# Key and value projections paired on TensorE: interleaved row-half matmuls, a reordered schedule and matching PSUM bank bookkeeping

A Trainium2 kernel in raw Bass, reviewed for correctness before it was run.

## The reference

~~~python
import numpy as np
import jax
import jax.numpy as jnp
def _softmax(x, axis=-1):
    return jax.nn.softmax(x, axis=axis)
def _gelu(x):
    return jax.nn.gelu(x, approximate=True)
def _silu(x):
    return jax.nn.silu(x)
def _sigmoid(x):
    return jax.nn.sigmoid(x)
def _layernorm(x, axis=-1, eps=1e-05):
    m = jnp.mean(x, axis=axis, keepdims=True)
    v = jnp.var(x, axis=axis, keepdims=True)
    return (x - m) / jnp.sqrt(v + eps)
def _scatter_add(tgt, idx, src, axis=0):
    return tgt.at[idx].add(src)
def _segment_sum(src, seg, n):
    return jax.ops.segment_sum(src, seg, n)
kernel_name = 'mk_macaron_d1_jaxref_r2_a0cfcf'
def setup_inputs(seed: int=0):
    np.random.seed(seed)
    _w = jnp.asarray
    def _L0_attn_setup():
        import jax, jax.numpy as jnp
        import numpy as np
        import math
        B, T, E = (1, 1024, 512)
        H = 16
        D = E // H
        L = 64
        key = jax.random.key(seed)
        ks = jax.random.split(key, 7)
        s = lambda fan: 1.0 / math.sqrt(fan)
        return {'hidden_states': jax.random.normal(ks[0], (B, T, E), dtype=jnp.float32), 'Wq': jax.random.normal(ks[1], (E, E), dtype=jnp.float32) * s(E), 'Wk_down': jax.random.normal(ks[2], (L, E), dtype=jnp.float32) * s(E), 'Wv_down': jax.random.normal(ks[3], (L, E), dtype=jnp.float32) * s(E), 'q_to_latent': jax.random.normal(ks[4], (H, D, L), dtype=jnp.float32) * s(D), 'v_up': jax.random.normal(ks[5], (H, L, D), dtype=jnp.float32) * s(L), 'Wout': jax.random.normal(ks[6], (E, E), dtype=jnp.float32) * s(E)}
    _L0_attn_in = _L0_attn_setup()
    def _L0_ffn_setup():
        import jax, jax.numpy as jnp
        import numpy as np
        CAPACITY_RATIO = 0.75
        key = jax.random.key(seed)
        k1, k2, k3 = jax.random.split(key, 3)
        B, L, D = (4, 4096, 512)
        x = jax.random.normal(k1, (B, L, D), dtype=jnp.float32)
        w_router = jax.random.normal(k2, (D,), dtype=jnp.float32) * 0.02
        w_block = jax.random.normal(k3, (D, D), dtype=jnp.float32) * 0.02
        return {'x': x, 'w_router': w_router, 'w_block': w_block}
    _L0_ffn_in = _L0_ffn_setup()
    _d = {'L0_attn_hidden_states': _L0_attn_in['hidden_states'], 'L0_attn_Wq': _L0_attn_in['Wq'], 'L0_attn_Wk_down': _L0_attn_in['Wk_down'], 'L0_attn_Wv_down': _L0_attn_in['Wv_down'], 'L0_attn_q_to_latent': _L0_attn_in['q_to_latent'], 'L0_attn_v_up': _L0_attn_in['v_up'], 'L0_attn_Wout': _L0_attn_in['Wout'], 'L0_ffn_w_router': _L0_ffn_in['w_router'], 'L0_ffn_w_block': _L0_ffn_in['w_block']}
    _x0 = _d['L0_attn_hidden_states']
    _d['L0_attn_hidden_states'] = jax.random.normal(jax.random.fold_in(jax.random.key(seed), 1), (8, 1024, 512), dtype=_x0.dtype)
    del _x0
    return _d
def reference(L0_attn_hidden_states, L0_attn_Wq, L0_attn_Wk_down, L0_attn_Wv_down, L0_attn_q_to_latent, L0_attn_v_up, L0_attn_Wout, L0_ffn_w_router, L0_ffn_w_block):
    def _L0_attn_ref(hidden_states, Wq, Wk_down, Wv_down, q_to_latent, v_up, Wout):
        import jax, jax.numpy as jnp
        import numpy as np
        import math
        B, T, E = (1, 1024, 512)
        H = 16
        D = E // H
        L = 64
        b, t, e = hidden_states.shape
        h, d, l = q_to_latent.shape
        Q = (hidden_states @ Wq.T).reshape(b, t, h, d)
        latent_k = hidden_states @ Wk_down.T
        latent_v = hidden_states @ Wv_down.T
        q_lat = jnp.einsum('bthd,hdl->bthl', Q, q_to_latent)
        logits = jnp.einsum('bthl,bsl->bhts', q_lat, latent_k) / math.sqrt(l)
        causal = jnp.tril(jnp.ones((t, t), dtype=bool))
        logits = jnp.where(causal[None, None], logits, jnp.float32(-1e+30))
        attn = jax.nn.softmax(logits, axis=-1)
        ctx_lat = jnp.einsum('bhts,bsl->bhtl', attn, latent_v)
        heads = jnp.einsum('bhtl,hld->bthd', ctx_lat, v_up)
        out = heads.reshape(b, t, h * d) @ Wout.T
        return out
    def _L0_ffn_ref(x, w_router, w_block):
        import jax, jax.numpy as jnp
        import numpy as np
        CAPACITY_RATIO = 0.75
        B, L, D = x.shape
        k = max(1, int(L * CAPACITY_RATIO))
        scores = jnp.einsum('bld,d->bl', x, w_router)
        _, top_idx = jax.lax.top_k(scores, k)
        selected = jnp.take_along_axis(x, top_idx[:, :, None], axis=1)
        processed = jax.nn.gelu(jnp.einsum('bkd,de->bke', selected, w_block))
        batch_idx = jnp.arange(B)[:, None]
        out = x.at[batch_idx, top_idx].set(processed)
        return out
    x = L0_attn_hidden_states
    x = x + 0.5 * _L0_ffn_ref(_layernorm(x, axis=-1), L0_ffn_w_router, L0_ffn_w_block)
    x = x + _L0_attn_ref(_layernorm(x, axis=-1), L0_attn_Wq, L0_attn_Wk_down, L0_attn_Wv_down, L0_attn_q_to_latent, L0_attn_v_up, L0_attn_Wout)
    x = x + 0.5 * _L0_ffn_ref(_layernorm(x, axis=-1), L0_ffn_w_router, L0_ffn_w_block)
    return x
_drawn_inputs = setup_inputs
def setup_inputs(seed=0):
    import zlib
    import numpy as np
    out = dict(_drawn_inputs(seed))
    spreads = {}
    factors = {}
    for name, (base, spread) in spreads.items():
        noise = np.random.default_rng([zlib.crc32(name.encode()), seed]).standard_normal(out[name].shape)
        drawn = base * np.exp(spread * noise) if base else spread * noise
        out[name] = jnp.asarray(drawn.astype(out[name].dtype))
    for name, factor in factors.items():
        out[name] = (out[name] * factor).astype(out[name].dtype)
    return out
~~~

## The kernel before

This version passed the check below.

Parts that the change does not touch are left out, as marked.

~~~python
from contextlib import ExitStack
import concourse.bass as bass
from concourse import mybir
F32 = mybir.dt.float32
F32R = mybir.dt.float32r
BF16 = mybir.dt.bfloat16
ACT = mybir.ActivationFunctionType
ALU = mybir.AluOpType
AX_X = mybir.AxisListType.X
P = 128
BANK = 512
EPS = 1e-5
CAPACITY = 0.75
FAR = -1e30
B, T, E, L, DH = 8, 1024, 512, 64, 32
HD = E
NT, NK, NQ, HQ, NC = T // P, E // P, HD // P, P // DH, T // BANK
TC = NT // NC
KEEP = max(1, int(T * CAPACITY))
SCALE = float(L) ** -0.5
SLOTS = 4
class Once:
# ... lines 23 to 34 left out
SCORES = [[(1, 0)], [(1, 1)], [(1, 2)], [(1, 3)], [(1, 4)], [(1, 5), (1, 7)], [(1, 6), (0, 2)], [(0, 0)], [(0, 1), (0, 3)]]
MAXIMA = [[(7, 0)], [(6, 0)], [(5, 0)], [(4, 0)], [(7, 1)], [(6, 1), (4, 1)], [(5, 1), (1, 0)], [(3, 0)], [(2, 0), (0, 0)]]
ADDED = [[(1, 0)], [(1, 1)], [(1, 2)], [(1, 3)], [(1, 4)], [(1, 5), (1, 7)], [(1, 6)], [(0, 0), (0, 2)], [(0, 1), (0, 3)]]
UNITS = len(SCORES)
LAST = {1: 6, 0: 8}
LAST_TILE = {1: 6, 0: 3}
UNIT_OF = {seg: u for u, segs in enumerate(SCORES) for seg in segs}
def score_parts(u):
    at, out = 0, []
    for c, j in SCORES[u]:
        out.append((c, j, at, width(c, j)))
        at += width(c, j)
    assert at == BANK
    return out
def max_parts(u):
    at, out = 0, []
    for i, n in MAXIMA[u]:
        out.append((i, n, at, key_width(i, n)))
        at += key_width(i, n)
    assert at == BANK
    return out
def weave(main, extra, first, last):
    out, at = [], 0
    for n, chunk in enumerate(main):
        out += chunk
        upto = len(extra) * min(max(n + 1 - first, 0), last - first) // (last - first)
# ... lines 61 to 67 left out
def program_order():
# ... lines 69 to 72 left out
    def dot(f, b, i):
        return [("SD", f, b, i)] + ([("SM", f, b, i // TC)] if i % TC == TC - 1 else [])
    def layer(f, b, i):
        return [("F", f, b, i), ("G", f, b, i)]
    def summed(b, i):
        return [("CB", 0, b, i)] + stats(1, b, i)
    def opening():
        out = []
        for c in range(NC):
            for i in range(TC * c, TC * (c + 1)):
                out += stats(0, 0, i)
            out += scales(0, 0, c)
        out += [("NO", 0, 0, 0), ("NO", 0, 0, 1)]
        for i in range(NT):
            out += [("T", 0, 0, i)] + ([("NO", 0, 0, i + 2)] if i + 2 < NT else []) + dot(0, 0, i)
            out += [("WS", 0)] if i == TC else [("SC", 0, 0, 0)] if i == 5 else []
        out += [("SC", 0, 0, 1)]
        for i in range(TC):
            out += layer(0, 0, i) + [("RT", 0, 0, 2 * i), ("RT", 0, 0, 2 * i + 1)]
            out += [("WS", 1), ("WS", 2), ("WS", 3)] if i == 1 else []
        out += [("RF", 0, 0)] + [("GX", 0, 0, i) for i in range(NT)]
        out += layer(0, 0, 4) + layer(0, 0, 5) + summed(0, 0) + summed(0, 1)
        out += layer(0, 0, 6) + summed(0, 2) + summed(0, 3) + scales(1, 0, 0) + [("WS", 4)] + layer(0, 0, 7)
        out += [("NO", 1, 0, 0), ("NO", 1, 0, 1)]
        after = [summed(0, 4), summed(0, 5), summed(0, 6), summed(0, 7) + scales(1, 0, 1)]
        for i in range(TC):
            out += [("T", 1, 0, i)] + ([("NO", 1, 0, i + 2)] if i + 2 < TC else []) + after[i]
        out += [("LAT", 0, 0), ("XS", 0, 0), ("NO", 1, 0, 4), ("NO", 1, 0, 5), ("K", 0, 0, 0)]
        out += [("Q", 0, 0, 0), ("T", 1, 0, 4), ("NO", 1, 0, 6), ("T", 1, 0, 5), ("NO", 1, 0, 7)]
        out += [("Q", 0, 1, 0), ("T", 1, 0, 6), ("T", 1, 0, 7)] + maxima(0, 0, 7) + [("LAT", 0, 1), ("XS", 0, 1)]
        out += [("XL", 1, 0), ("XL", 1, 1), ("K", 0, 0, 1), ("Q", 0, 0, 1)]
        beside = [[("Q", 0, 1, 1)], [("K", 0, 1, 0), ("K", 0, 1, 1)], [("V", 0, 0), ("V", 0, 1)], [("Q", 0, 2, 0)],
                  [("Q", 0, 2, 1)], [("Q", 0, 3, 0)], [("Q", 0, 3, 1)], [("V", 0, 2), ("V", 0, 3), ("V", 0, 4)]]
        for u, rest in zip((0, 1, 2, 3, 4, 5, 6, 8), beside):
            out += maxima(0, 0, u) + rest + sum([gathered(0, 0, c) for c in range(NC) if LAST[c] == u], [])
            out += turned(0, 0, 1) if u == 8 else []
        out += [("V", 0, 5), ("V", 0, 6), ("V", 0, 7), ("K", 0, 2, 0), ("K", 0, 2, 1)] + turned(0, 0, 0)
        return out + [("K", 0, 3, 0), ("K", 0, 3, 1)]
    def project(b, left):
        out = [("G", 0, b, 0), ("G", 0, b, 1)]
        out += layer(0, b, 2) + layer(0, b, 3) + summed(b, 0) + summed(b, 1)
        out += layer(0, b, 4) + summed(b, 2) + summed(b, 3) + scales(1, b, 0)
        out += layer(0, b, 5) + summed(b, 4) + [("NO", 1, b, 0)]
        out += layer(0, b, 6) + summed(b, 5) + [("NO", 1, b, 1)] + layer(0, b, 7)
        after = [summed(b, 6), [], [], summed(b, 7) + scales(1, b, 1)]
        for i in range(TC):
            out += [("T", 1, b, i)] + ([("NO", 1, b, i + 2)] if i + 2 < TC else []) + left[i] + after[i]
        out += [("LAT", b, 0), ("XS", b, 0), ("NO", 1, b, 4), ("NO", 1, b, 5)]
        out += [("Q", b, 0, 0), ("Q", b, 1, 0), ("K", b, 0, 0), ("T", 1, b, 4), ("NO", 1, b, 6)]
        out += [("Q", b, 2, 0), ("T", 1, b, 5), ("NO", 1, b, 7), ("T", 1, b, 6)] + maxima(b, 0, 7)
        out += [("Q", b, 3, 0), ("T", 1, b, 7)] + maxima(b, 0, 8) + [("LAT", b, 1), ("XS", b, 1)]
        out += [("XR", b - 1, 0), ("XR", b - 1, 1)]
        splits = [[("HS", b - 1, g, c)] for c in range(NC) for g in range(NQ)]
        keys = [[("K", b, n // NC, n % NC)] for n in range(NT)]
        loads = [[("W2", b - 1, "o", g)] for g in range(NQ)]
        out += [("Q", b, 0, 1)] + loads[0] + keys[1] + [("V", b, 0)] + splits[0] + [("V", b, 1)] + splits[1]
        out += [("Q", b, 1, 1)] + loads[1] + maxima(b, 0, 0) + splits[2] + [("Q", b, 2, 1)] + loads[2] + maxima(b, 0, 1) + splits[3]
        out += keys[2] + [("V", b, 2), ("Q", b, 3, 1)] + loads[3] + maxima(b, 0, 2) + keys[3] + [("V", b, 3)] + splits[4]
        out += keys[4] + [("V", b, 4)] + splits[5] + maxima(b, 0, 3) + keys[5] + [("V", b, 5)] + splits[6]
        out += keys[6] + [("V", b, 6)] + splits[7] + maxima(b, 0, 4) + keys[7] + [("V", b, 7)]
        return out
    def maxima(b, g, u):
        return [("MX", b, g, u, 0), ("MX", b, g, u, 1)]
    def gathered(b, g, c):
        return [("MC", b, g, c)]
    def turned(b, g, c):
        return [("XT", b, g, c)]
    def attention(b):
        units = [(g, u) for g in range(NQ) for u in range(UNITS)]
        groups = [[] for _ in range(NQ)]
        def combined(n, p):
            g, u = units[n]
            if g + 1 < NQ:
                return [("S", b, g, u, p), ("MX", b, g + 1, u, 1 - p)]
            return [("S", b, g, u, 0), ("S", b, g, u, 1)] if p == 0 else []
        def closes(n):
            g, u = units[n]
            return [(b, g + 1, c) for c in range(NC) if LAST[c] == u] if g + 1 < NQ else []
        def mask(n):
            g, u = units[n]
            return [("AM", b, g, c, j) for c, j in SCORES[u] if diagonal(c, j)]
        def added(n, add):
            g, u = units[n]
# ... lines 156 to 171 left out
    def back(b):
        def more(kind, *rest):
            return kind(b + 1, 0, *rest)
        def turn(i):
            return [("T", 2, b, i)] + ([("NO", 2, b, i + 2)] if i + 2 < NT else [])
        def added(i):
            return [("O", b, i)] + stats(2, b, i)
        out = added(0) + added(1) + more(maxima, 5) + added(2) + added(3) + scales(2, b, 0)
        out += added(4) + [("NO", 2, b, 0), ("NO", 2, b, 1)] + more(maxima, 6) + added(5) + turn(0)
        out += added(6) + more(gathered, 1) + turn(1) + added(7) + more(gathered, 0) + more(turned, 1)
        out += [("VA", 2, b, 1), ("RS", 2, b, 1)] + turn(2)[:1] + dot(1, b, 0) + [("NM", 2, b, 1)] + more(turned, 0)
        out += ([("W2", b + 2, "q", 0)] if b + 2 < B else [])
        out += layer(1, b, 0) + turn(3)[:1] + [("NO", 2, b, 4), ("NO", 2, b, 5)] + dot(1, b, 1) + dot(1, b, 2)
        out += layer(1, b, 1) + turn(4) + dot(1, b, 3) + turn(5) + dot(1, b, 4) + turn(6) + [("SC", 1, b, 0)] + turn(7) + dot(1, b, 5)
        out += layer(1, b, 2) + dot(1, b, 6) + dot(1, b, 7) + layer(1, b, 3) + [("SC", 1, b, 1)]
        out += layer(1, b, 4) + [("RT", 1, b, 0), ("RT", 1, b, 1)] + layer(1, b, 5)
        return out
    def closing(b, left):
# ... lines 190 to 192 left out
        def turn(i):
            after = (i + 2) % NT
            return [("T", 2, b, i)] + ([("NO", 2, b, after)] if i % TC < 2 else [])
        for i in range(TC, NT):
            out += added(i)
        out += scales(2, b, 1) + [("NO", 2, b, 4), ("NO", 2, b, 5)] + added(0) + added(1) + turn(4)
        out += added(2) + turn(5) + dot(1, b, 4) + added(3) + turn(6) + dot(1, b, 5) + scales(2, b, 0) + turn(7) + dot(1, b, 6)
        out += dot(1, b, 7) + [("NO", 2, b, 0), ("NO", 2, b, 1)] + layer(1, b, 4) + [("SC", 1, b, 1)]
        out += dot(1, b, 0) + dot(1, b, 1) + dot(1, b, 2) + dot(1, b, 3) + turn(0)
        out += turn(1) + layer(1, b, 5) + [("SC", 1, b, 0)] + turn(2) + turn(3)
# ... lines 203 to 210 left out
    def ending(b):
# ... lines 212 to 214 left out
        return out
    sched = [("XL", 0, 0), ("XL", 0, 1)] + opening()
    for b in range(B):
        groups, left = attention(b)
        if b > 0:
# ... lines 220 to 223 left out
            tail = ending(b - 1)
            tail.append([("XL", b + 1, c) for c in range(NC)] if b + 1 < B else [("XR", b, c) for c in range(NC)])
            groups[0] = [weave(groups[0], tail, 3, len(groups[0]) // 2 + 3)]
        if b + 1 < B:
            ahead = [[e] for c in range(NC) for i in range(TC * c, TC * (c + 1))
                     for e in stats(0, b + 1, i) + (scales(0, b + 1, c) if i % TC == TC - 1 else [])]
            groups[1] = [weave(groups[1], ahead, 0, len(groups[1]))]
            groups[2] += [[("NO", 0, b + 1, 0), ("NO", 0, b + 1, 1)]]
            chunks = groups[3]
            for u in range(NT):
                chunks[2 * u] += [("T", 0, b + 1, u)]
                chunks[2 * u + 1] += [("NO", 0, b + 1, u + 2)] if u + 2 < NT else []
            for i in range(NT):
                chunks[i // 2] += dot(0, b + 1, i)
                chunks[6 + i] += [("RT", 0, b + 1, i)]
            chunks[3] += [("SC", 0, b + 1, 0)]
            chunks[5] += [("SC", 0, b + 1, 1)]
            chunks[14] += [("RF", 0, b + 1)] + [("GX", 0, b + 1, i) for i in range(NT)]
            chunks[15] += [("F", 0, b + 1, 0)]
            chunks[17] += [("F", 0, b + 1, 1)]
        else:
            for n, (g, c) in enumerate((g, 1 - c) for g in range(NQ - 1) for c in range(NC)):
                groups[NQ - 1][2 * n + 5] += [("HS", b, g, c)]
        sched += sum(sum(groups, []), [])
        if b + 1 < B:
            sched += project(b + 1, left) + back(b)
        else:
            sched += closing(b, left)
    beside, taken = {}, set()
    for e, after in zip(sched, sched[1:]):
        if e not in taken and e[0] in ("S", "MX") and after[0] in ("S", "MX") and (e[0] != after[0] or e[:4] == after[:4]):
            beside[e] = after
            taken.add(after)
    return sched, beside
def macaron(nc, x, w_q, w_lat, w_qk, w_vu, w_out, w_router, w_block, scratch_q, scratch_o, spill_x, out):
    sched, beside = program_order()
    assert len(set(sched)) == len(sched)
    nth, counts = {}, {}
    for e in sched:
        counts[e[0]] = nth[e] = counts.get(e[0], 0) + 1
    x1_nth, load_nth = {}, {}
    for e in sched:
        if e[0] in ("O", "CB"):
            x1_nth[e] = len(x1_nth) + 1
        if e[0] in ("XL", "XR"):
            load_nth[e] = 1 + sum(1 for o in load_nth if o[2] == e[2])
    steps = [e[1:4] for e in sched if e[0] == "S" and e[4] == 0]
    step_nth = {e: n for n, e in enumerate(steps)}
    beside_of = {m: e for e, m in beside.items()}
    ahead_of = {e: ("S", *e[1:4], 1) for e in beside if e[0] == "S" and e[4] == 0 and beside[e][0] == "MX"}
    begun = set(ahead_of.values())
    banks, users, ring = {}, {}, {}
    before = {}
    def take(kind, first, size, count):
        ring[kind] = ring.get(kind, 0) + count
        return [first + n % size for n in range(ring[kind] - count, ring[kind])]
    queue = list(range(6))
    def from_queue(count):
        own = queue[:count]
        del queue[:count]
        return own
    def used_by(one):
        for place, n in enumerate(banks[one]):
            users[n] = (one, place)
    def earlier_users(own):
        return [users[n] for n in own if n in users]
    for e in sched:
        k = e[0]
        if e in beside_of:
            continue
        if k == "S":
            one = beside[e]
            if e in begun:
                banks[one] = from_queue(2)
                before[one] = earlier_users(banks[one])
                used_by(one)
            else:
                own = from_queue(4)
                banks[e], banks[one] = own[0::2], own[1::2]
                before[e] = earlier_users(own)
                used_by(e)
                used_by(one)
            freeing = [banks[m][place] for place in range(2) for m in (e, one)]
            if e in ahead_of:
                second = ahead_of[e]
                banks[second] = from_queue(2)
                before[second] = earlier_users(banks[second])
                used_by(second)
            queue.extend(freeing)
            continue
        if k == "XT" and e[2] > 0 or k in ("T", "SC", "F") and e[1] == 0 and e[2] > 0 and (k != "F" or e[3] < 2):
            banks[e] = from_queue(1)
            before[e] = earlier_users(banks[e])
            used_by(e)
            queue.extend(banks[e])
            continue
        if k == "MX":
            early = e[2] == 0 and (e[3] not in (5, 6) or e[1] == 0)
            own = take("H", 0, 8, 4) if early else take("N", 0, 4, 4)
            banks[e], banks[beside[e]] = own[1::2], own[0::2]
        elif k == "XT":
            own = banks[e] = take("N", 0, 4, 1)
        elif k in ("PV", "DEN"):
            own = banks[e] = [6 + (k == "DEN")]
        elif (k in ("T", "SC", "F") and e[1] == 0) or (k == "T" and e[1] == 1 and e[3] < TC):
            own = banks[e] = take("G", 0, 6, 1)
        elif (k == "T" and e[1] == 1) or k in ("LAT", "Q", "K", "V"):
            own = banks[e] = take("H", 0, 8, 1)
        elif k == "F" and e[3] >= 6 and e[2] + 1 < B:
            own = banks[e] = [e[3]]
        elif k in ("T", "SC", "F", "O"):
            own = banks[e] = take("B", 4, 4, 1)
        else:
            continue
        if k in ("PV", "DEN") and e[4] > 0:
            continue
        before[e] = [users[n] for n in own if n in users]
        for one in (e, beside.get(e)):
            if one:
                for place, n in enumerate(banks[one]):
                    users[n] = (one, place)
    with ExitStack() as ctx:
        top = [-(-nc.sbuf_base // 32) * 32]
        def over(name, offset, shape, dt=F32):
            return nc.alloc_sbuf_tensor_at(name=name, shape=shape, dtype=dt, offset=offset)
        def sb(name, shape, dt=F32):
            size = 2 if dt == BF16 else 4
            for n in shape[1:]:
                size *= n
            offset = top[0]
            top[0] += -(-size // 32) * 32
            assert top[0] <= nc.sbuf_usable_end, (name, top[0], nc.sbuf_usable_end)
            return over(name, offset, shape, dt)
        def sem(name):
            return ctx.enter_context(nc.semaphore(name))
        x1 = sb("x1", [P, NT, E])
        wb_h, wb_l = sb("wb_h", [P, NK, E], F32R), sb("wb_l", [P, NK, E], F32R)
        w2_h, w2_l = sb("w2_h", [P, NK, E], F32R), sb("w2_l", [P, NK, E], F32R)
        wlat_h, wlat_l = sb("wlat_h", [P, NK, P], F32R), sb("wlat_l", [P, NK, P], F32R)
        wkv_h, wkv_l = sb("wkv_h", [P, HD], F32R), sb("wkv_l", [P, HD], F32R)
        wr = sb("wr", [P, E])
        region = [top[0] + 32768 * n for n in range(3)]
        top[0] += 3 * 32768
        parts = [[over(f"qk{n}_{m}", region[n] + 4096 * m, [P, T], F32R) for m in range(8)] for n in range(3)]
        nt_h = [over(f"nt{n}_h", region[n], [P, NT, NK, P], F32R) for n in range(3)]
        nt_l = [over(f"nt{n}_l", region[n] + 16384, [P, NT, NK, P], F32R) for n in range(3)]
        nt_act = [over(f"nt{n}_act", region[n], [P, NT, NK, P]) for n in range(3)]
        prs = [over(f"pr{n}", region[n], [P, SLOTS, HQ, BANK]) for n in range(3)]
        raw_b, raw_o, raw_q = (over(f"raw_{w}", region[0] + 8192 * n, [P, NK, E]) for n, w in enumerate("boq"))
        raw_lat = over("raw_lat", region[0] + 24576, [P, NK, P])
        raw_kv = over("raw_kv", region[0] + 26624, [P, HD])
# ... lines 375 to 381 left out
        srow, junk = sb("srow", [P, T]), sb("junk", [P, 2, T], BF16)
        lat_h, lat_l = over("lat_h", row_at, [P, T], F32R), over("lat_l", row_at + 4096, [P, T], F32R)
        rden = sb("rden", [P, BANK])
        rc = sb("rc", [P, BANK // DH, 1])
# ... lines 386 to 399 left out
        psum = ctx.enter_context(nc.psum_tensor("psum", [P, 8 * BANK], F32))
# ... lines 401 to 415 left out
        q_done, qh_ready, ql_ready = sem("q_done"), sem("qh_ready"), sem("ql_ready")
        k_done, kh_ready, kl_ready = sem("k_done"), sem("kh_ready"), sem("kl_ready")
        v_done, v_ready = sem("v_done"), sem("v_ready")
        mx_done, mx_free, max_ready = sem("mx_done"), sem("mx_free"), sem("max_ready")
        s_done, exp_ready, mask_ready = sem("s_done"), sem("exp_ready"), sem("mask_ready")
        pv_done, ac_ready, den_done, den_free = sem("pv_done"), sem("ac_ready"), sem("den_done"), sem("den_free")
        xt_done, xt_free = sem("xt_done"), sem("xt_free")
        heads_ready, hsh_ready, hsl_ready, o_done = sem("heads_ready"), sem("hsh_ready"), sem("hsl_ready"), sem("o_done")
        def freed(e, place):
            k = e[0]
            if k == "S":
# ... lines 427 to 435 left out
            if k == "F":
                return gelu_ready, nth["G", *e[1:]]
            sems = {"T": tl_ready, "SC": srow_ready, "LAT": latl_ready, "Q": ql_ready, "K": kl_ready,
                    "V": v_ready, "XT": xt_free}
            return sems[k], nth[e]
# ... lines 441 to 453 left out
        def exps_of(b, g, c, j):
            at, w = next((at, w) for *seg, at, w in score_parts(UNIT_OF[c, j]) if seg == [c, j])
            return pr_of(b, g, UNIT_OF[c, j])[:, :, at:at + w], w
        w2_loads = [e for e in sched if e[0] == "W2"]
        w2_nth = {e: 32 * (n + 1) for n, e in enumerate(w2_loads)}
        last_o = NT
        block = ctx.enter_context(nc.Block())
        @block.sync
        def _(eng):
# ... lines 463 to 465 left out
            raws = [(raw_b, w_block), (raw_lat, w_lat), (raw_kv, None), (raw_o, w_out), (raw_q, w_q)]
            for e in sched:
                k = e[0]
                if k == "XL":
                    b, c = e[1:]
                    if b == 1:
                        sp.wait_ge(x_sp[c], 16)
                        sp.wait_ge(no_ready, nth["NO", 1, 0, TC * c + TC - 1])
                    elif b > 1:
                        sp.wait_ge(x_out[c], 16 * (b - 1))
                    eng.dma_start(x1[:, TC * c:TC * (c + 1), :],
                                  x[b, rows(c), :].rearrange("(i p) e -> p i e", p=P)).then_inc(x_in[c], 16)
                    if (b, c) == (0, 1):
                        eng.dma_start(wr[:], w_router.rearrange("(o e) -> o e", o=1).broadcast_to([P, E])).then_inc(wr_in, 16)
                        for n, (dst, src) in enumerate(raws):
                            if src is None:
                                eng.dma_start(dst[0:L, :], w_qk).then_inc(raw_in[n], 16)
# ... lines 483 to 497 left out
                elif k == "XR":
                    b, c = e[1:]
                    if b + 1 < B:
                        sp.wait_ge(x_sp[c], 16 * (b + 2))
                        sp.wait_ge(no_ready, nth["NO", 1, b + 1, TC * c + TC - 1])
                    else:
                        sp.wait_ge(x_out[c], 16 * b)
# ... lines 505 to 539 left out
        def _(eng):
# ... lines 541 to 555 left out
            for e in sched:
# ... lines 557 to 563 left out
                elif k == "GX":
                    f, b, i = e[1:]
                    pool.wait_ge(route_ready, nth["RF", f, b])
                    pool.wait_ge(no_ready, nth["NO", 2 * f, b, i])
                    nc.gpsimd.tensor_scalar(x1[:, i, :], x1[:, i, :], gain[:, f, i:i + 1], shift[:, f, i:i + 1],
                                            ALU.mult, ALU.add).then_inc(gx_ready, 1)
# ... lines 570 to 583 left out
        def _(eng):
# ... lines 585 to 590 left out
            for e in sched:
# ... lines 592 to 614 left out
                elif k == "SC":
                    f, b, c = e[1:]
                    latents = b + 1 if f and b + 1 < B else b if f else b - 1
                    if latents >= 0:
                        act.wait_ge(v_done, nth["V", latents, NT - 1])
                        act.wait_ge(k_done, nth["K", latents, NQ - 1, NC - 1])
                    if f or b:
                        act.wait_ge(route_ready, nth["RF", f, b] - 1)
                    act.wait_ge(sc_done, nth[e])
                    copy(srow[:, c * BANK:(c + 1) * BANK], bank(e)).then_inc(srow_ready, 1)
                elif k == "G":
# ... lines 626 to 629 left out
                    nc.scalar.activation(act_of(f, b, i), bank(("F", f, b, i)).rearrange("p (k t) -> p k t", k=NK),
                                         ACT.Gelu_apprx_tanh).then_inc(gelu_ready, 1)
                elif k == "LAT":
                    b, c = e[1:]
                    act.wait_ge(lat_done, nth[e])
                    act.wait_ge(route_ready, nth["RF", 0, b])
                    copy(lat_h[:, c * BANK:(c + 1) * BANK], bank(e)).then_inc(lath_ready, 1)
                elif k == "Q":
                    b, g, c = e[1:]
# ... lines 639 to 642 left out
                elif k == "K":
                    b, g, c = e[1:]
                    act.wait_ge(k_done, nth[e])
                    copy(qk_of(b, g)[2][:, c * BANK:(c + 1) * BANK], bank(e)).then_inc(kh_ready, 1)
                elif k == "V":
                    act.wait_ge(v_done, nth[e])
                    copy(v_sb[:, e[2], :], bank(e)).then_inc(v_ready, 1)
                elif k == "HS":
# ... lines 651 to 658 left out
                elif k == "S":
# ... lines 660 to 662 left out
                    if n >= SLOTS:
                        was = steps[n - SLOTS]
                        act.wait_ge(den_done, max(nth["DEN", *was[0:2], *seg] for seg in SCORES[was[2]]))
                    if g == 0 and u in (0, 2) and b:
                        act.wait_ge(f_done, nth["F", 1, b - 1, TC - 1 if u == 0 else NT - 1])
                    for place in range(2):
# ... lines 669 to 677 left out
        def _(eng):
            pe = Once(eng)
            pe.wait_ge(consts, 7)
            pe.wait_ge(minus_ready, 1)
            def passes(o, a, b, n, a_cols, b_cols):
                terms = [(a[0], b[0]), (a[0], b[1]), (a[1], b[0])]
                for k in range(n):
                    for t, (lhs, rhs) in enumerate(terms):
                        m = eng.matmul(o, a_cols(lhs, k), b_cols(rhs, k), start=(k == 0 and t == 0),
                                       stop=(k == n - 1 and t == 2))
                return m
            def scores_pass(e, n, place, t):
# ... lines 690 to 695 left out
                if t < 3:
                    eng.matmul(o, (k_h, k_h, k_l)[t][own, P * j:P * (j + 1)], (q_h, q_l, q_h)[t][own, queries],
                               start=(t == 0 and at == 0), stop=False, skip_group_check=True)
                else:
                    m = eng.matmul(o, minus[row_at:row_at + 1, :].broadcast_to([1, P]), mrow[row_at:row_at + 1, queries],
                                   start=False, stop=True, skip_group_check=True)
                    if place == 1 and at + w == BANK:
                        m.then_inc(s_done, 1)
            def maxima_pass(e, n, place, t):
# ... lines 705 to 708 left out
                m = eng.matmul(bank(e, place)[:, at:at + w], (q_h, q_h, q_l)[t][own, P * i:P * (i + 1)],
                               (k_h, k_l, k_h)[t][own, BANK * block:BANK * block + w], start=(t == 0 and at == 0),
                               stop=(t == 2), skip_group_check=True)
                if t == 2 and place == 1 and at + w == BANK:
                    m.then_inc(mx_done, 1)
            for e in sched:
                k = e[0]
                for user in before.get(e, ()):
                    pe.wait_ge(*freed(*user))
                if k == "T":
                    s, b, i = e[1:]
                    pe.wait_ge(no_ready, nth["NO", s, b, i])
                    slot = nth["NO", s, b, i] % 2
                    for n in range(NK):
                        m = eng.transpose(bank(e)[:, n * P:(n + 1) * P], norm[:, slot, n * P:(n + 1) * P], ident[:])
                    m.then_inc(t_done, 1)
                elif k == "SC":
                    f, b, c = e[1:]
                    pe.wait_ge(scol_ready, nth["SM", f, b, c])
                    for n in range(TC):
                        m = eng.transpose(bank(e)[:, n * P:(n + 1) * P], scol[:, TC * c + n:TC * c + n + 1].broadcast_to([P, P]),
                                          ident[:])
                    m.then_inc(sc_done, 1)
                elif k == "F":
                    f, b, i = e[1:]
                    pe.wait_ge(split, 2)
                    pe.wait_ge(tl_ready, nth["T", 2 * f, b, i])
                    passes(bank(e), nt_of(2 * f, b), (wb_h, wb_l), NK, lambda t, n: t[:, i, n, :],
                           lambda w, n: w[:, n, :]).then_inc(f_done, 1)
                elif k == "LAT":
                    b, c = e[1:]
                    pe.wait_ge(split, 4)
                    pe.wait_ge(tl_ready, nth["T", 1, b, TC * (c + 1) - 1])
                    passes(bank(e), (wlat_h, wlat_l), nt_of(1, b), NK, lambda w, n: w[:, n, :],
                           lambda t, n: t[:, TC * c:TC * (c + 1), n, :]).then_inc(lat_done, 1)
                elif k == "Q":
                    b, g, c = e[1:]
                    pe.wait_ge(split, 10)
                    if b >= 2:
                        pe.wait_ge(w2_in, w2_nth["W2", b, "q", 0])
                    pe.wait_ge(tl_ready, nth["T", 1, b, TC * (c + 1) - 1])
                    passes(bank(e), (w2_h, w2_l), nt_of(1, b), NK, lambda w, n: w[:, n, P * g:P * (g + 1)],
                           lambda t, n: t[:, TC * c:TC * (c + 1), n, :]).then_inc(q_done, 1)
                elif k == "K":
                    b, g, c = e[1:]
                    pe.wait_ge(split, 6)
                    pe.wait_ge(latl_ready, nth["LAT", b, c])
                    passes(bank(e), (wkv_h, wkv_l), (lat_h, lat_l), 1, lambda w, n: w[0:L, P * g:P * (g + 1)],
                           lambda t, n: t[0:L, c * BANK:(c + 1) * BANK]).then_inc(k_done, 1)
                elif k == "V":
                    b, i = e[1:]
                    pe.wait_ge(latl_ready, nth["LAT", b, i // TC])
                    passes(bank(e), (lat_h, lat_l), (wkv_h, wkv_l), 1, lambda t, n: t[L:P, P * i:P * (i + 1)],
                           lambda w, n: w[L:P, :]).then_inc(v_done, 1)
                elif k in ("S", "MX") and e not in beside_of:
                    pair = (e, beside[e])
                    for kind, b, g, u, p in pair:
                        if kind == "S":
                            for c, j in SCORES[u]:
                                pe.wait_ge(row[c], 16 * (NQ * b + g + 1))
                        else:
                            for i, n in MAXIMA[u]:
                                pe.wait_ge(kl_ready, nth["K", b, g, n])
                                pe.wait_ge(ql_ready, nth["Q", b, g, i // TC])
                    if e in begun:
                        for user in before[beside[e]]:
                            pe.wait_ge(*freed(*user))
                    for t in range(3 if e in begun else 4):
                        if t == 3 and e in ahead_of:
                            for user in before[ahead_of[e]]:
                                pe.wait_ge(*freed(*user))
                        for n in range(len(SCORES[e[3]])):
                            for m in pair:
                                for place in range(2):
                                    if m[0] == "S":
                                        scores_pass(m, n, place, t + (m in begun))
                                    elif t < 3:
                                        maxima_pass(m, n, place, t)
                                    elif e in ahead_of:
                                        scores_pass(ahead_of[e], n, place, 0)
                elif k == "XT":
                    b, g, c = e[1:]
                    pe.wait_ge(max_ready, nth["MC", b, g, c])
                    eng.transpose(bank(e)[0:HQ * TC, 0:P], mx[:, c, :, :].rearrange("p h i -> p (h i)"), ident[:]
                                  ).then_inc(xt_done, 1)
                elif k == "PV":
                    b, g, c, j = e[1:]
                    own, w = exps_of(b, g, c, j)
                    pe.wait_ge(exp_ready, 2 * nth["S", b, g, UNIT_OF[c, j], 1])
                    if diagonal(c, j):
                        pe.wait_ge(mask_ready, nth["AM", b, g, c, j])
                    pe.wait_ge(v_ready, nth["V", b, NT - 1])
                    for h in range(HQ):
                        m = eng.matmul(bank(e)[h * DH:(h + 1) * DH, BANK - w:BANK], v_sb[:, j, P * g + DH * h:P * g + DH * (h + 1)],
# ... lines 803 to 811 left out
                elif k == "O":
                    b, i = e[1:]
                    pe.wait_ge(w2_in, w2_nth["W2", min(b, B - 2), "o", NQ - 1])
                    pe.wait_ge(hsl_ready, nth["HS", b, NQ - 1, i // TC])
                    passes(bank(e), nt_of(2, b), (w2_h, w2_l), NK, lambda t, n: t[:, i, n, :],
                           lambda w, n: w[:, n, :]).then_inc(o_done, 1)
        @block.vector
        def _(eng):
# ... lines 820 to 825 left out
            def settled():
                dve.wait_ge(dve_step, count[0])
            lows = [(wb_l, raw_b, wb_h), (wlat_l, raw_lat, wlat_h), (wkv_l, raw_kv, wkv_h),
                    (w2_l, raw_o, w2_h), (w2_l, raw_q, w2_h)]
            dve.wait_ge(consts, 7)
            for e in sched:
                k = e[0]
                if k == "WS":
# ... lines 834 to 837 left out
                elif k == "ST":
                    s, b, i = e[1:]
                    if s == 0:
                        dve.wait_ge(x_in[i // TC], 16 * load_nth["XL", b, i // TC])
                    else:
                        dve.wait_ge(x1_ready, x1_nth[("CB", 0, b, i) if s == 1 else ("O", b, i)])
# ... lines 844 to 864 left out
                elif k == "SD":
                    f, b, i = e[1:]
                    dve.wait_ge(wr_in, 16)
                    settled()
                    latents = b + 1 if f and b + 1 < B else b if f else b - 1
                    if latents >= 0:
                        dve.wait_ge(v_done, nth["V", latents, NT - 1])
                        dve.wait_ge(k_done, nth["K", latents, NQ - 1, NC - 1])
                    step(nc.vector.scalar_tensor_tensor(out=junk[:, 0, 0:E], in0=x1[:, i, :], scalar=mv[:, i, 0:1], in1=wr[:],
                                                        op0=ALU.subtract, op1=ALU.mult, accum_out=dots[:, i:i + 1]))
# ... lines 875 to 912 left out
                elif k == "LAT":
                    b, c = e[1:]
                    cols = slice(c * BANK, (c + 1) * BANK)
                    dve.wait_ge(lath_ready, nth[e])
                    nc.vector.tensor_tensor(lat_l[:, cols], bank(e), lat_h[:, cols].bitcast(F32), ALU.subtract).then_inc(latl_ready, 1)
                elif k == "Q":
                    b, g, c = e[1:]
# ... lines 920 to 977 left out
def kernel(**inputs):
# ... lines 979 to 996 left out
    aps = {name: nc.dram_tensor(f"{name}_dram", a.shape, F32, kind="ExternalInput").ap() for name, a in arrays.items()}
    shapes = {"scratch_q": (2, P, NK, E), "scratch_o": (2, P, NK, E), "spill_x": (2, T, E)}
    kept = [nc.dram_tensor(name, shape, F32, kind="Internal").ap() for name, shape in shapes.items()]
    result = nc.dram_tensor("out_dram", x.shape, F32, kind="ExternalOutput").ap()
# ... lines 1001 to 1004 left out
~~~

## The change

Each key projection contracts over partitions 0 to 63 and each value projection over partitions 64 to 127, so either alone leaves half of the array's rows idle. The change places every `K` directly before a `V` in the schedule, records the pair in `beside`, and issues their three split-precision passes alternately so that the two row halves can overlap. Each half keeps its own PSUM bank, its own completion semaphore and its own evacuation on ScalarE.

~~~diff
--- before.py
+++ after.py
@@ -96,19 +96,19 @@
         out += [("NO", 1, 0, 0), ("NO", 1, 0, 1)]
         after = [summed(0, 4), summed(0, 5), summed(0, 6), summed(0, 7) + scales(1, 0, 1)]
         for i in range(TC):
             out += [("T", 1, 0, i)] + ([("NO", 1, 0, i + 2)] if i + 2 < TC else []) + after[i]
-        out += [("LAT", 0, 0), ("XS", 0, 0), ("NO", 1, 0, 4), ("NO", 1, 0, 5), ("K", 0, 0, 0)]
+        out += [("LAT", 0, 0), ("XS", 0, 0), ("NO", 1, 0, 4), ("NO", 1, 0, 5), ("K", 0, 0, 0), ("V", 0, 0)]
         out += [("Q", 0, 0, 0), ("T", 1, 0, 4), ("NO", 1, 0, 6), ("T", 1, 0, 5), ("NO", 1, 0, 7)]
         out += [("Q", 0, 1, 0), ("T", 1, 0, 6), ("T", 1, 0, 7)] + maxima(0, 0, 7) + [("LAT", 0, 1), ("XS", 0, 1)]
-        out += [("XL", 1, 0), ("XL", 1, 1), ("K", 0, 0, 1), ("Q", 0, 0, 1)]
-        beside = [[("Q", 0, 1, 1)], [("K", 0, 1, 0), ("K", 0, 1, 1)], [("V", 0, 0), ("V", 0, 1)], [("Q", 0, 2, 0)],
-                  [("Q", 0, 2, 1)], [("Q", 0, 3, 0)], [("Q", 0, 3, 1)], [("V", 0, 2), ("V", 0, 3), ("V", 0, 4)]]
+        out += [("XL", 1, 0), ("XL", 1, 1), ("K", 0, 0, 1), ("V", 0, 1), ("Q", 0, 0, 1)]
+        beside = [[("Q", 0, 1, 1)], [("K", 0, 1, 0), ("V", 0, 2)], [("K", 0, 1, 1), ("V", 0, 3)], [("Q", 0, 2, 0)],
+                  [("Q", 0, 2, 1)], [("Q", 0, 3, 0)], [("Q", 0, 3, 1)], [("K", 0, 2, 0), ("V", 0, 4), ("K", 0, 2, 1), ("V", 0, 5)]]
         for u, rest in zip((0, 1, 2, 3, 4, 5, 6, 8), beside):
             out += maxima(0, 0, u) + rest + sum([gathered(0, 0, c) for c in range(NC) if LAST[c] == u], [])
             out += turned(0, 0, 1) if u == 8 else []
-        out += [("V", 0, 5), ("V", 0, 6), ("V", 0, 7), ("K", 0, 2, 0), ("K", 0, 2, 1)] + turned(0, 0, 0)
-        return out + [("K", 0, 3, 0), ("K", 0, 3, 1)]
+        out += [("K", 0, 3, 0), ("V", 0, 6)] + turned(0, 0, 0)
+        return out + [("K", 0, 3, 1), ("V", 0, 7)]
     def project(b, left):
         out = [("G", 0, b, 0), ("G", 0, b, 1)]
         out += layer(0, b, 2) + layer(0, b, 3) + summed(b, 0) + summed(b, 1)
         out += layer(0, b, 4) + summed(b, 2) + summed(b, 3) + scales(1, b, 0)
@@ -117,16 +117,16 @@
         after = [summed(b, 6), [], [], summed(b, 7) + scales(1, b, 1)]
         for i in range(TC):
             out += [("T", 1, b, i)] + ([("NO", 1, b, i + 2)] if i + 2 < TC else []) + left[i] + after[i]
         out += [("LAT", b, 0), ("XS", b, 0), ("NO", 1, b, 4), ("NO", 1, b, 5)]
-        out += [("Q", b, 0, 0), ("Q", b, 1, 0), ("K", b, 0, 0), ("T", 1, b, 4), ("NO", 1, b, 6)]
+        out += [("Q", b, 0, 0), ("Q", b, 1, 0), ("K", b, 0, 0), ("V", b, 0), ("T", 1, b, 4), ("NO", 1, b, 6)]
         out += [("Q", b, 2, 0), ("T", 1, b, 5), ("NO", 1, b, 7), ("T", 1, b, 6)] + maxima(b, 0, 7)
         out += [("Q", b, 3, 0), ("T", 1, b, 7)] + maxima(b, 0, 8) + [("LAT", b, 1), ("XS", b, 1)]
         out += [("XR", b - 1, 0), ("XR", b - 1, 1)]
         splits = [[("HS", b - 1, g, c)] for c in range(NC) for g in range(NQ)]
         keys = [[("K", b, n // NC, n % NC)] for n in range(NT)]
         loads = [[("W2", b - 1, "o", g)] for g in range(NQ)]
-        out += [("Q", b, 0, 1)] + loads[0] + keys[1] + [("V", b, 0)] + splits[0] + [("V", b, 1)] + splits[1]
+        out += [("Q", b, 0, 1)] + loads[0] + keys[1] + [("V", b, 1)] + splits[0] + splits[1]
         out += [("Q", b, 1, 1)] + loads[1] + maxima(b, 0, 0) + splits[2] + [("Q", b, 2, 1)] + loads[2] + maxima(b, 0, 1) + splits[3]
         out += keys[2] + [("V", b, 2), ("Q", b, 3, 1)] + loads[3] + maxima(b, 0, 2) + keys[3] + [("V", b, 3)] + splits[4]
         out += keys[4] + [("V", b, 4)] + splits[5] + maxima(b, 0, 3) + keys[5] + [("V", b, 5)] + splits[6]
         out += keys[6] + [("V", b, 6)] + splits[7] + maxima(b, 0, 4) + keys[7] + [("V", b, 7)]
@@ -253,8 +253,12 @@
     for e, after in zip(sched, sched[1:]):
         if e not in taken and e[0] in ("S", "MX") and after[0] in ("S", "MX") and (e[0] != after[0] or e[:4] == after[:4]):
             beside[e] = after
             taken.add(after)
+    for e, after in zip(sched, sched[1:]):
+        if e[0] == "K":
+            assert after[0] == "V"
+            beside[e] = after
     return sched, beside
 def macaron(nc, x, w_q, w_lat, w_qk, w_vu, w_out, w_router, w_block, scratch_q, scratch_o, spill_x, out):
     sched, beside = program_order()
     assert len(set(sched)) == len(sched)
@@ -288,9 +292,9 @@
     def earlier_users(own):
         return [users[n] for n in own if n in users]
     for e in sched:
         k = e[0]
-        if e in beside_of:
+        if e in beside_of and k != "V":
             continue
         if k == "S":
             one = beside[e]
             if e in begun:
@@ -338,9 +342,9 @@
         if k in ("PV", "DEN") and e[4] > 0:
             continue
         before[e] = [users[n] for n in own if n in users]
         for one in (e, beside.get(e)):
-            if one:
+            if one and one[0] != "V":
                 for place, n in enumerate(banks[one]):
                     users[n] = (one, place)
     with ExitStack() as ctx:
         top = [-(-nc.sbuf_base // 32) * 32]
@@ -752,15 +756,21 @@
                 elif k == "K":
                     b, g, c = e[1:]
                     pe.wait_ge(split, 6)
                     pe.wait_ge(latl_ready, nth["LAT", b, c])
-                    passes(bank(e), (wkv_h, wkv_l), (lat_h, lat_l), 1, lambda w, n: w[0:L, P * g:P * (g + 1)],
-                           lambda t, n: t[0:L, c * BANK:(c + 1) * BANK]).then_inc(k_done, 1)
-                elif k == "V":
-                    b, i = e[1:]
+                    v = beside[e]
+                    i = v[2]
                     pe.wait_ge(latl_ready, nth["LAT", b, i // TC])
-                    passes(bank(e), (lat_h, lat_l), (wkv_h, wkv_l), 1, lambda t, n: t[L:P, P * i:P * (i + 1)],
-                           lambda w, n: w[L:P, :]).then_inc(v_done, 1)
+                    for user in before[v]:
+                        pe.wait_ge(*freed(*user))
+                    for t, (w, l) in enumerate([(wkv_h, lat_h), (wkv_h, lat_l), (wkv_l, lat_h)]):
+                        m = eng.matmul(bank(e), w[0:L, P * g:P * (g + 1)], l[0:L, c * BANK:(c + 1) * BANK],
+                                       start=(t == 0), stop=(t == 2))
+                        if t == 2:
+                            m.then_inc(k_done, 1)
+                        m = eng.matmul(bank(v), l[L:P, P * i:P * (i + 1)], w[L:P, :], start=(t == 0), stop=(t == 2))
+                        if t == 2:
+                            m.then_inc(v_done, 1)
                 elif k in ("S", "MX") and e not in beside_of:
                     pair = (e, beside[e])
                     for kind, b, g, u, p in pair:
                         if kind == "S":
~~~

## The check

The check is the build for the chip, then a run in the instruction-level simulator with its race detector on. The run must end, and the outputs must be finite and agree with the reference within bounds. The ways it can end:

A. it passes
B. a data race: two accesses to the same memory (SBUF, PSUM or DRAM) that nothing orders, a PSUM bank conflict among them
C. a semaphore race: a wait that different increments can meet, or an increment or clear that is not ordered with a wait and can change what the wait sees
D. deadlock or hang: instructions wait on each other for ever, whether the build finds the cycle, the simulator stops, or the run times out
E. NaN or inf turns up in an output or on the way
F. wrong values: finite, but they differ from the reference by more than the check allows
G. a read of memory that was never written or still holds another tile's data, or an access out of bounds
H. the build refuses the kernel: no space, an operand or instruction that the hardware rules do not allow, or a check of the builder such as low-precision accumulation
I. the chip stops the program with an error

## The review, before the run

**Schedule.** In `opening`, the pairs are K00/V0, K01/V1, K10/V2, K11/V3, K20/V4, K21/V5, K30/V6 and K31/V7. In `project`, `keys[n]` is followed by V n for n = 1 to 7, and K(b,0,0) by V(b,0). The `assert after[0] == "V"` holds. V0 to V3 need `LAT` 0, which precedes them all. V4 to V7 follow `LAT` 1. No new wait points forward in the schedule, so no cycle appears.

**Counts.** `k_done` and `v_done` still rise once per event, in `nth` order. The PE loop does nothing at a `V` event except repeat satisfied waits.

**Numerics and operands.** K keeps its three terms in order. V has the same three products with the last two swapped. K reads `[0:L]` of both operands and V reads `[L:P]`, so the row groups differ. K and V take consecutive banks of the H ring, which are never equal. The Trainium skill's PSUM page forbids different row tiles in one bank at once, and that is respected. The two accumulation groups are in separate banks, so neither `start` clears the other's bits.

**SBUF reuse.** `v_sb` is written only after `v_done`, which follows the previous batch's PV matmuls on PE. `SC` and `SD` still wait for the last V and K before reusing the latent rows.

**PSUM ownership (least trusted).** Each writer waits on `before[e]`, built from `users`. V is let through by `if e in beside_of and k != "V"`, takes a bank, and gets its own `before`. The registration then reads:

`for one in (e, beside.get(e)): if one and one[0] != "V":`

When e is K, the test skips a V whose bank is not assigned yet, as it must. When e is V, `one` is V itself, so that is skipped too. `beside.get(V)` is None. No V ever enters `users`, so the bank's next writer waits for the owner before V. `freed` can still return `v_ready` for a V, but no bank user asks for it.

Another wait might cover this by accident, so here are the H banks for batch 0, starting at `LAT(0,0)`:

- LAT 0; K00 1; V0 2; Q000 3; T4 4; T5 5; Q010 6; T6 7; T7 0; MX7 1–4.
- LAT 5; K01 6; V1 7; Q001 0; MX0 1–4; Q011 5; MX1 6,7,0,1.
- K10 2; V2 3; MX2 4–7; K11 0; V3 1; MX3 2–5.

V0's bank 2 goes to MX7, which also waits for Q000 in bank 3. ScalarE copies Q000 after V0, so that reuse is ordered. V1's bank 7 is covered in the same way by Q001 in MX1.

V2's bank 3 goes to MX3. Its `before` names K10 (bank 2), the stale MX0 (bank 3) and MX2 (banks 4 and 5). K10's `kl_ready` shows only that ScalarE copied K10, which precedes V2's copy. The max reductions should be VectorE work, and VectorE has no V step visible between K10 and MX2.

MX3's data waits are K000 and Q001, both older than V2. K11 and V3, issued in between, wait only for MX1 and the latents. Nothing therefore orders `copy(v_sb[:, e[2], :], bank(e))` for V2 before PE's write of bank 3.

V3 (bank 1, retaken by MX4 in banks 7,0,1,2) is exposed in the same way. So is V7 (bank 1), against the first score unit's banks 0–3: K31's wait precedes V7's copy. PE's `v_ready` wait comes only at `PV`, too late for these.

In simulated time the copy may well finish first, so values could come out right. The race detector should still report a ScalarE read and a TensorE write of one bank with no ordering. A smaller doubt is a group check on the interleaved groups, but they are in different banks.

Chances: A 8%, B 83%, C 1%, D 2%, E 0.5%, F 3%, G 1%, H 1%, I 0.5%.
Forecast: B

## The result

The version failed with a data race.

~~~text
PsumBankConflict: PSUM bank conflict (core 0): PE WRITE(psum) and the earlier Activation READ(psum) both use PSUM bank 3, partitions 0-31, and nothing orders them: the earlier instruction is Activation instruction #60 and engine PE is only synchronized with Activation instructions through #59. Two engines may not access one 2048-byte PSUM bank within the same 32-partition quadrant at the same time, reads included and whether or not their bytes overlap (here partitions 0-127 on Activation and 0-127 on PE): the bank is one single-ported RAM per partition and the hardware does not arbitrate. On trn2 the NEFF runs to completion and NRT reports TRAINIUM_NC_ERROR_TYPE_PSUM_COLLISION (NRT_EXEC_COMPLETED_WITH_ERR, code 1004), a colliding read can return corrupted data and a colliding Activation or DVE write is mostly dropped; measured for every pairing of a PE write, an Activation read or write and a DVE read or write in one block, clean across quadrants and across banks. Order the two with a semaphore wait, or put them on different banks. (neuron-cc's scheduler fences such pairs, in a pass concourse does not run; Tile serializes the accesses to each PSUM bank.)
Prior Instruction I-1635 : ACT Activation wait:S[v_done]>=3 out=[dt.float32@v_sb_101_set+1024:[[4096, 128], [1, 512]]] in=[dt.float32@psum_set+1536:[[4096, 128], [1, 512]], 0, 1, 0] func=ActivationFunctionType.Copy  update:S[v_ready]++1
Current Instruction I-5565 :  PE Matmult wait:S[mx_free]>=15 out=[dt.float32@psum_set+1536:[[4096, 128], [1, 512]]] in=[dt.float32r@qk0_2_61_set:[[1024, 32], [1, 512]], dt.float32r@qk0_0_59_set+512:[[1024, 32], [1, 128]]] start_tensor_calc=True stop_tensor_calc=False tile_size=(32, 128) tile_position=(0, 0) 
~~~

## The repair

A later version passed the same check. Against the failing version:

~~~diff
--- before.py
+++ after.py
@@ -337,19 +337,19 @@
             own = banks[e] = [e[3]]
         elif k in ("T", "SC", "F", "O"):
             own = banks[e] = take("B", 4, 4, 1)
         else:
             continue
         if k in ("PV", "DEN") and e[4] > 0:
             continue
         before[e] = [users[n] for n in own if n in users]
         for one in (e, beside.get(e)):
-            if one and one[0] != "V":
+            if one and (one == e or one[0] != "V"):
                 for place, n in enumerate(banks[one]):
                     users[n] = (one, place)
     with ExitStack() as ctx:
         top = [-(-nc.sbuf_base // 32) * 32]
         def over(name, offset, shape, dt=F32):
             return nc.alloc_sbuf_tensor_at(name=name, shape=shape, dtype=dt, offset=offset)
         def sb(name, shape, dt=F32):
             size = 2 if dt == BF16 else 4
             for n in shape[1:]:
~~~

## Why

**The lines.** The bookkeeping loop lets a V through the early skip, gives it a bank from the H ring, and computes its own `before`. It then reaches:

`for one in (e, beside.get(e)):`
`if one and one[0] != "V":`

The test is needed when `e` is a K, because its partner V has no entry in `banks` yet. When `e` is the V itself, `one` is that same V, so it is skipped as well, and `beside.get(e)` gives None. No V ever becomes a value in `users`. The next writer of a V's bank waits for whoever held the bank before the V.

**The arithmetic.** In `opening`, the H ring runs as follows from `LAT(0,0)`:

- `LAT(0,0)` takes 0, K00 1, V0 2, Q000 3, T4 4, T5 5, Q010 6, T6 7, T7 0, and MX unit 7 takes 1–4.
- `LAT(0,1)` takes 5, K01 6, V1 7, Q001 0, MX unit 0 takes 1–4, Q011 5, and MX unit 1 takes 6, 7, 0, 1.
- K10 takes 2, V2 3, MX unit 2 takes 4–7, K11 0, V3 1, and MX unit 3 takes 2–5.

So V2 lies in bank 3 and MX unit 3 takes it next. The waits of that unit name K10 for bank 2, the stale MX unit 0 for bank 3, and MX unit 2 for banks 4 and 5.

**The tool's two instructions.** The prior one waits for `v_done` at 3, writes `v_sb` at offset 1024 (index 2 of 512), and reads PSUM at offset 1536, which is bank 3. It is the copy of V2. The current one reads `qk0_0` from column 512, which is query tile 4. `MAXIMA[3]` is `[(4, 0)]`, and `banks[e], banks[beside[e]] = own[1::2], own[0::2]` puts the unit's first matmul in bank 3.

The visible wait on `mx_free` at 15 fits the release of MX unit 2. That reading is an inference, because the `freed` lines for MX are left out. PE knows ScalarE only through instruction #59, and the V2 copy is #60. K10 directly precedes V2 in the schedule, so #59 is most likely K10's copy, reached through `kl_ready`.

**Why earlier V events passed.** V0's bank 2 and V1's bank 7 were also unregistered. MX units 7 and 1 also wait for Q000 and Q001, which ScalarE copies after V0 and V1. Those reuses were ordered by accident.

**The repair.** The condition becomes `if one and (one == e or one[0] != "V"):`. At a K event the partner V is still skipped. At the V event the V now registers itself. MX unit 3 then finds V2 in `before`, `freed` returns `v_ready` with `nth[e]`, and PE waits for the increment carried by `copy(v_sb[:, e[2], :], bank(e)).then_inc(v_ready, 1)`. That increment is on the reading instruction itself, so this cures the reuse and does not merely silence the check.

The later version changed only this line and passed. The interleaved K and V matmuls, the new schedule order, the `before[v]` waits and the early skip are therefore not at fault in themselves. The `before[v]` waits protect the V's own write, not the reuse after it.

**Not settled.** V3 in bank 1 and V7 in bank 1 look exposed by the same count, but the message shown names one conflict, and whether these two would also be reported was not run. Whether values would have been wrong was not run either.

## On a chip

It could do harm: the Trainium skill's PSUM page says a TensorE write beside a ScalarE read in one bank and quadrant raises a collision error (status 1004) and mostly spoils the read, and a matmul that came early would also overwrite V2 before it was copied. Whether the two would really overlap depends on timing, and no chip run is shown. This rests on that page, the tool message and the bank count.

## The review in hindsight

The review named the cause and the letter. The deciding step was to read the registration loop twice, once with `e` a K and once with `e` a V, and to conclude that "No V ever enters `users`". It then counted the ring until a reuse appeared that no other wait covered: "V2's bank 3 goes to MX3". The tool reported that same bank and that same pair.

It also separated the harmless cases from the harmful one. V0 and V1 were unregistered too, but a later Q in the same four banks ordered them. Without that step, the first failure would have been placed too early.

The statement about VectorE between K10 and MX unit 2 rested on the visible code and was worded so; the tool's "through #59" agrees with it. The remarks on V3 and V7 were not tested by the run, whose message names the V2 conflict alone.

## What to carry to other kernels

When two events are fused into one issue, walk the ownership table once for each partner: each must wait for the earlier user of its bank and must also be recorded as the user the next writer waits for. A filter that skips a partner whose bank is not yet assigned can also skip that partner at its own turn. Then count the bank ring past the first reuses, because a wait on a neighbouring bank can order some of them by accident and leave a later one bare.
